# A change to a kernel

A Trainium2 kernel in raw Bass. Each change is traced through the code before it is run; then its result is given, and at the end why.

## The inputs

From the reference program:

~~~python
kernel_name = 'mk_prb_d4_jaxref_r8_e42a52'
~~~

The reference program's inputs, by name, type and shape:

~~~text
L0_attn_x: float32 [4, 512, 256]
L0_attn_A: float32 [256, 64]
L0_attn_B: float32 [256, 64]
L0_attn_C_w: float32 [256, 256]
L0_attn_C_b: float32 [256]
L0_attn_D_w: float32 [256, 256]
L0_attn_D_b: float32 [256]
L0_attn_log_delta: float32 [256]
L0_ffn_in_gamma: float32 [256]
L0_ffn_in_beta: float32 [256]
L0_ffn_agg_w: float32 [256, 256]
L0_ffn_agg_b: float32 [256]
L0_ffn_pn_gamma: float32 [256]
L0_ffn_pn_beta: float32 [256]
L0_ffn_d1_w: float32 [256, 1024]
L0_ffn_d1_b: float32 [1024]
L0_ffn_d2_w: float32 [1024, 256]
L0_ffn_d2_b: float32 [256]
L0_ffn_bc_w: float32 [256, 256]
L0_ffn_bc_b: float32 [256]
L0_ffn_gate_w: float32 [256, 256]
L0_ffn_gate_b: float32 [256]
L0_ffn_out_gamma: float32 [256]
L0_ffn_out_beta: float32 [256]
L1_ffn_gate_w: float32 [32, 256]
L1_ffn_gate_b: float32 [32]
L1_ffn_w_gate: float32 [32, 256, 128]
L1_ffn_b_gate: float32 [32, 128]
L1_ffn_w_up: float32 [32, 256, 128]
L1_ffn_b_up: float32 [32, 128]
L1_ffn_w_down: float32 [32, 128, 256]
L1_ffn_b_down: float32 [32, 256]
L2_attn_Wq: float32 [256, 1024]
L2_attn_Wk: float32 [256, 1024]
L2_attn_Wv: float32 [256, 2048]
L2_attn_Wg: float32 [256, 2048]
L2_attn_Ws: float32 [256, 1024]
L2_attn_Wo: float32 [2048, 256]
L2_attn_g_norm_weight: float32 [128]
L2_ffn_ln1_w: float32 [256]
L2_ffn_ln2_w: float32 [256]
L2_ffn_kv_d_w: float32 [256, 64]
L2_ffn_q_d_w: float32 [256, 64]
L2_ffn_k_u_w: float32 [64, 128]
L2_ffn_v_u_w: float32 [64, 256]
L2_ffn_q_u_w: float32 [64, 128]
L2_ffn_rope_k_w: float32 [256, 128]
L2_ffn_rope_q_w: float32 [64, 128]
L2_ffn_o_w: float32 [256, 256]
L2_ffn_sh_gate: float32 [256, 128]
L2_ffn_sh_up: float32 [256, 128]
L2_ffn_sh_down: float32 [128, 256]
L2_ffn_r_gate: float32 [7, 256, 128]
L2_ffn_r_up: float32 [7, 256, 128]
L2_ffn_r_down: float32 [7, 128, 256]
L2_ffn_router_w: float32 [256, 7]
L2_ffn_router_b: float32 [7]
L3_attn_qkv: float32 [256, 768]
L3_attn_o_proj: float32 [256, 256]
L3_attn_gamma: float32 [256]
L3_attn_beta: float32 [256]
L3_ffn_gate_w: float32 [256, 8]
L3_ffn_w0: float32 [8, 256, 512]
L3_ffn_w1: float32 [8, 256, 512]
L3_ffn_wo: float32 [8, 512, 256]
L3_ffn_decoder_segment_ids: int32 [4, 256]
L3_ffn_decoder_positions: int32 [4, 256]
~~~

## The kernel

This version passes the check below. Parts that the changes do not touch are left out, as marked.

~~~python
from contextlib import ExitStack
import numpy as np
import concourse.bass as bass
from concourse import mybir
F32 = mybir.dt.float32
ALU = mybir.AluOpType
ACT = mybir.ActivationFunctionType
AX = mybir.AxisListType
P = 128
B, T, D = 4, 512, 256
TOK = B * T
TILES = TOK // P
DC = D // P
GROUPS = TILES // 2
TB = T // P
# ... lines 16 to 23 left out
    def __init__(self, eng, sem, base=0, total=None):
        self.eng, self.sem, self.base, self.total, self.n = eng, sem, base, total, 0
# ... lines 26 to 34 left out
class Stage:
    def __init__(self, nc, keep, scope, name):
        self.nc, self.keep, self.scope, self.name = nc, keep, scope, name
    def sem(self, name):
        handle = self.nc.alloc_semaphore(name=f"{self.name}_{name}")
        self.keep.append(handle)
        return handle
    def sb(self, name, shape):
        return self.scope.enter_context(self.nc.sbuf_tensor(f"{self.name}_{name}", shape, F32))
    def sb_parts(self, name, shape):
        r = mybir.dt.float32r
        return Split(*(self.scope.enter_context(self.nc.sbuf_tensor(f"{self.name}_{name}_{x}", shape, r))
                       for x in ("hi", "lo")))
    def ps(self, name, shape):
        return self.scope.enter_context(self.nc.psum_tensor(f"{self.name}_{name}", shape, F32))
class Split:
    def __init__(self, hi, lo):
        self.hi, self.lo = hi, lo
# ... lines 53 to 56 left out
        ins = pe.matmul(out, a, b, start=start and k == 0, stop=stop and k == 2, **kw)
# ... lines 58 to 64 left out
def in_chunks(w):
    if len(w.shape) == 1:
        return w.rearrange("(c p) -> p c", p=P)
    return w.rearrange("(c p) n -> p c n", p=P)
# ... lines 69 to 75 left out
    sem = st.sem
# ... lines 77 to 79 left out
        def _(sp):
            sp.dma_start(core.consts[:], dram["consts"]).then_inc(consts_in, 16)
            for p in range(2):
                sp.dma_start(core.x[:, p::2, :], token_rows(dram["L0_attn_x"], p)).then_inc(x_in, 16)
            sp.wait_ge(consts_in, 16)
            sp.wait_ge(x_in, 32)
# ... lines 86 to 99 left out
def normalise(nc, st, core, src, tok_out, out_T, eps, rms=False, gain=None, shift=None, also_load=None):
    sem = st.sem
    raw = st.sb("raw", [P, TILES, 6])
    mean, var, rstd = (st.sb(n, [P, TILES]) for n in ("mean", "var", "rstd"))
    SLOTS = 4
    row = st.sb("row", [P, SLOTS, D])
    turned = st.ps("turned", [P, SLOTS, 512])
# ... lines 107 to 113 left out
        def _(sp):
            if gain is not None:
                sp.dma_start(gs[:, 0, :], in_chunks(gain), allow_slow_non_contiguous=True).then_inc(gain_in, 16)
            if shift is not None:
                sp.dma_start(gs[:, 1, :], in_chunks(shift), allow_slow_non_contiguous=True).then_inc(gain_in, 16)
            if also_load is not None:
                also_load(sp)
# ... lines 121 to 141 left out
        def _(pool):
            pool.wait_ge(dve_step, 9 if rms else 7)
            pool.tensor_tensor(rstd[:], var[:], core.consts[:, C_HALF:C_HALF + TILES],
                               ALU.pow).then_inc(rstd_ready, 1)
        @block.tensor
        def _(pe):
            with pe.Fori(0, TILES // SLOTS) as i:
                for j in range(SLOTS):
                    pe.wait_ge(rows_ready, SLOTS * i + j + 1)
                    for c in range(DC):
                        ins = pe.transpose(turned[:, j, c * P:(c + 1) * P], row[:, j, c * P:(c + 1) * P],
                                           core.ident)
                    ins.then_inc(rows_turned, 1)
# ... lines 155 to 175 left out
def layer0_mix(nc, st, core, dram, gsT, gateT, last_rows):
    sem = st.sem
    H = 1024
    HC = H // P
# ... lines 180 to 183 left out
    cols = st.sb("cols", [P, 5, DC])
# ... lines 185 to 192 left out
    tT, hT = st.sb("tT", [P, DC, B]), st.sb("hT", [P, HC, B])
# ... lines 194 to 290 left out
        def _(pool):
            for n in range(KS + 1):
                pool.wait_ge(s["dve_step"], n * TSTEPS + 8)
                pool.tensor_tensor(rstd[:], var[:], core.consts[0:B, C_HALF:C_HALF + 1],
                                   ALU.pow).then_inc(s["rstd_ready"], 1)
# ... lines 296 to 327 left out
            dve.tensor_copy(tT[:], pS[:, 0:DC * B].rearrange("p (c b) -> p c b", b=B)).then_inc(s["t_copied"], 1)
# ... lines 329 to 343 left out
                dve.tensor_copy(tT[:], pS[:, 0:DC * B].rearrange("p (c b) -> p c b", b=B)).then_inc(s["t_copied"], 1)
# ... lines 345 to 353 left out
            dve.tensor_copy(tT[:], pS[:, 0:DC * B].rearrange("p (c b) -> p c b", b=B)).then_inc(s["t_copied"], 1)
# ... lines 355 to 364 left out
def layer0_join(nc, st, core, dram, gsT, ffT):
    sem = st.sem
    y = core.xn
    SLOTS = 4
# ... lines 369 to 373 left out
    gb_in, slot_ready, slot_free, turned = (sem(n) for n in ("gb_in", "slot_ready", "slot_free", "turned"))
# ... lines 375 to 379 left out
        def _(sp):
            for k, n in enumerate(("L0_ffn_out_gamma", "L0_ffn_out_beta")):
                sp.dma_start(gb[:, k, :], on_all_partitions(dram[n], P)).then_inc(gb_in, 16)
        @block.gpsimd
        def _(pool):
            pool.wait_ge(dve_step, 7)
            pool.tensor_tensor(rstd[:], var[:], core.consts[:, C_HALF:C_HALF + TILES],
                               ALU.pow).then_inc(rstd_ready, 1)
            with pool.Fori(0, GROUPS) as g:
                wait_apart(pool, shifted, g + 1, pool_waited)
                x = core.x[:, bass.ds(2 * g, 2), :]
                pool.tensor_tensor(x, y[:, bass.ds(2 * g, 2), :], x, ALU.add)
        @block.scalar
        def _(act):
            act.preload_act_table(ACT.Copy)
            with act.Fori(0, TILES // SLOTS) as i:
                for j in range(SLOTS):
                    g, p = SLOTS // 2 * i + j // 2, j % 2
                    wait_apart(act, slot_free, SLOTS * i + j + 1, act_waited)
                    for c in range(DC):
                        act.activation(slot[:, j, c, :], col_group(gsT, g, p)[:, c, :], ACT.Copy,
                                       scale=core.ab_sum[:, c:c + 1])
                    act.activation(slot[:, j, DC:2 * DC, :], col_group(ffT, g, p), ACT.Copy).then_inc(slot_ready, 1)
        @block.tensor
        def _(pe):
            with pe.Fori(0, TILES // SLOTS) as i:
                for j in range(SLOTS):
                    pe.wait_ge(slot_ready, SLOTS * i + j + 1)
                    for k in range(2 * DC):
                        ins = pe.transpose(back[:, j, k * P:(k + 1) * P], slot[:, j, k, :], core.ident)
                    ins.then_inc(turned, 1)
# ... lines 411 to 437 left out
def layer1_attention(nc, st, core):
    sem = st.sem
# ... lines 440 to 443 left out
    inv, part = st.sb("inv", [P, 2, H2]), st.sb("part", [P, 2, H2, HD])
    ps = st.ps("scores", [P, 4, 2, DC, P])
    po = st.ps("out", [P, 2, 512])
    ones, keys_ready, vals_ready, scores_ready = (sem(n) for n in ("ones", "keys_ready", "vals_ready", "scores_ready"))
    exp_ready, masked, out_ready, inv_ready, scaled, tile_done = (sem(n) for n in (
        "exp_ready", "masked", "out_ready", "inv_ready", "scaled", "tile_done"))
# ... lines 450 to 452 left out
    with nc.Block() as block:
# ... lines 454 to 471 left out
            def scores(g, p, first=False):
                pe.wait_ge(keys_ready, 2 * g + p + 1)
                if not first:
                    pe.wait_ge(exp_ready, 2 * g + p)
                for h, (c, j) in enumerate(heads):
                    rows = keys[32 * j:32 * j + 32, p, c, :]
                    ins = pe.matmul(ps[:, j, p, c, :], rows, rows, start=True, stop=True)
                ins.then_inc(scores_ready, 1)
# ... lines 480 to 496 left out
        def _(act):
            act.preload_act_table(ACT.Exp)
            with act.Fori(0, GROUPS) as g:
                for p in range(2):
                    act.wait_ge(scores_ready, 2 * g + p + 3)
                    act.activation(e[:, p, :, :].rearrange("q (c j) k -> q j c k", c=DC), ps[:, :, p, :, :], ACT.Exp,
                                   scale=HD ** -0.5).then_inc(exp_ready, 1)
# ... lines 504 to 531 left out
def split(nc, st, src, dst):
    hi_ready = st.sem("hi_ready")
    with nc.Block() as block:
        @block.scalar
        def _(act):
            for b in range(B):
                cols = slice(b * T, (b + 1) * T)
                act.activation(dst.hi[:, :, cols], src[:, :, cols], ACT.Copy).then_inc(hi_ready, 1)
        @block.vector
        def _(dve):
            for b in range(B):
                cols = slice(b * T, (b + 1) * T)
                dve.wait_ge(hi_ready, b + 1)
                dve.tensor_tensor(dst.lo[:, :, cols], src[:, :, cols], dst.hi[:, :, cols].bitcast(F32), ALU.subtract)
def layer2_abc(nc, st, core, dram, a):
    sem = st.sem
    HP, DK, DV, NCH = 8, 64, 128, TB
    PV = 2 * DV
    PER = 2 * B
# ... lines 551 to 556 left out
    qT, kT, eT = (st.sb(n, [P, 2, T]) for n in ("qT", "kT", "eT"))
# ... lines 558 to 569 left out
    oT = st.sb("oT", [P, 2, T])
# ... lines 571 to 580 left out
    w_in, w_hi, w_split = [sem("w0_in"), sem("w1_in")], sem("w_hi"), sem("w_split")
# ... lines 582 to 585 left out
    def bank(name):
# ... lines 587 to 597 left out
    def load(sp, slot, hp):
        for k, n in enumerate(("Ws", "Wq", "Wk")):
            sp.dma_start(w_qks(w_raw, slot)[:, k, :, :], in_chunks(dram["L2_attn_" + n])[:, :, bass.ds(hp * P, P)]
                         ).then_inc(w_in[slot], 16)
        for k, n in enumerate(("Wv", "Wg")):
            sp.dma_start(w_vg(w_raw, slot)[:, k, :, :], in_chunks(dram["L2_attn_" + n])[:, :, bass.ds(hp * PV, PV)]
                         ).then_inc(w_in[slot], 16)
        sp.dma_start(w_o[:, slot, :, :], in_chunks(dram["L2_attn_Wo"])[:, bass.ds(hp * 2, 2), :]
                     ).then_inc(w_in[slot], 16)
# ... lines 607 to 618 left out
    with nc.Block() as block:
        @block.sync
        def _(sp):
            sp.dma_start(gnorm[:], dram["L2_attn_g_norm_weight"].unsqueeze(1),
                         allow_slow_non_contiguous=True).then_inc(s["once_in"], 16)
            for slot in range(2):
                load(sp, slot, slot)
            with sp.Fori(1, ROUNDS) as i:
                for slot in range(2):
                    sp.wait_ge(s["y_ready"], (i - 1) * PER + (slot + 1) * B)
                    load(sp, slot, i * 2 + slot)
# ... lines 630 to 655 left out
        def _(pe):
# ... lines 657 to 681 left out
            def project_tokens(name, half, u, k):
# ... lines 683 to 685 left out
                for t in range(2):
                    at = b * T + (2 * half + t) * P
# ... lines 688 to 693 left out
            def turn(fill, src, need, done, u):
                ring_free(fill, u)
                pe.wait_ge(s[need], u + 1)
                for t in range(NCH):
                    ins = pe.transpose(bank(fill)[:, t * P:(t + 1) * P], src[:, t * P:(t + 1) * P], core.ident)
                ins.then_inc(s[done], 1)
            def scores(u, k):
# ... lines 701 to 704 left out
                for c in range(NCH):
                    for h in range(2):
                        rows, cols = slice(DK * h, DK * h + DK), slice(c * P, (c + 1) * P)
# ... lines 708 to 732 left out
            def emit(u, k):
                slot = (k // B) % 2
                pe.wait_ge(s["oT_ready"], u + 1)
                for t in range(NCH):
                    for h in range(2):
                        cols = oT[:, h, :].rearrange("d (g q p) -> d g p q", q=P, p=2)[:, t // 2, t % 2, :]
# ... lines 739 to 758 left out
            def weights(u, k):
# ... lines 760 to 762 left out
                for c in range(NCH):
                    for h in range(2):
                        rows, cols = slice(DK * h, DK * h + DK), slice(c * P, (c + 1) * P)
# ... lines 766 to 792 left out
            def unit(u, k, first, last):
                kn = (k + 1) % PER
                def project(steps):
                    if not last:
                        part(steps, u + 1, kn)
# ... lines 798 to 939 left out
                dve.tensor_tensor(x, pyy, x, ALU.add).then_inc(s["y_added"], 1)
# ... lines 941 to 983 left out
class Attention2Weights:
    def __init__(self, st, dram):
# ... lines 986 to 991 left out
        self.loaded = st.sem("w2_loaded")
# ... lines 993 to 997 left out
        self.total = 16 * len(self.loads)
    def load(self, sp):
        for dst, src in self.loads:
            sp.dma_start(dst, src).then_inc(self.loaded, 16)
def layer2_attention(nc, st, core, dram, aT, w):
    sem = st.sem
    H, LAT, HD = 16, 64, 16
    G = 4 * B
    VW = HD + 1
# ... lines 1007 to 1016 left out
    turn = work[:, 0:4 * T].rearrange("q (i k t) -> q i k t", i=2, k=2)
    rot = work[:, 4 * T:8 * T].rearrange("q (i t) -> q i t", i=4)
    inv = work[:, 0:64].rearrange("q (i t h) -> q i t h", i=2, t=2)
    o = work[:, T:T + 2 * TB * D].rearrange("q (i t d) -> q i t d", i=2, t=TB)
    oT = work[:, 5 * T:9 * T].rearrange("q (i c t) -> q i c t", i=2, c=DC)
# ... lines 1022 to 1072 left out
    with nc.Block() as block:
        @block.tensor
        def _(pe):
# ... lines 1076 to 1080 left out
            def project(b):
# ... lines 1082 to 1087 left out
                for o_ in range(DC):
                    cols = slice(o_ * P, (o_ + 1) * P)
# ... lines 1090 to 1101 left out
                    for t in range(2):
                        at = (2 * o_ + t) * P
# ... lines 1104 to 1106 left out
            def scores(ps, g, k, n, i):
                (b, c, p), (q, k0, k1, at) = of(g), S_PIECES[k[1]][n]
                j = 2 * k[0] + i
                return pe.matmul(ps[:, i, at:at + k1 - k0], qm[strip(j), p, c, b * T + q * P:b * T + (q + 1) * P],
                                 keys[strip(j), p, c, b * T + k0:b * T + k1], start=(n == 0), stop=(k[1] > 0),
                                 skip_group_check=True)
            def turned(ps, g, k, n, i):
                (b, c, p), (kb, at) = of(g), T_PIECES[k[1]][n]
                j = 2 * k[0] + i
                return pe.matmul(ps[:, i, at:at + T - kb * P], keys[strip(j), p, c, b * T + kb * P:b * T + (kb + 1) * P],
                                 qm[strip(j), p, c, b * T + kb * P:(b + 1) * T], start=(n == 0), stop=True,
                                 skip_group_check=True)
            def fill(g, pair, k_s, k_t):
# ... lines 1120 to 1123 left out
                pt = free(("t", behind) + k_t) if with_t else None
# ... lines 1125 to 1130 left out
                if with_s and k_s[1] == 0:
                    for i in range(2):
                        last_s = pe.matmul(ps[:, i, :], mask[:, 0, :], mask[:, 1:5, :], start=False, stop=True,
                                           skip_group_check=True)
# ... lines 1135 to 1138 left out
            def values(g):
                b, c, p = of(g)
                po = free(("sums", g))[:, 0, :]
                for kb, done in ((0, 5), (1, 6), (3, 6), (2, 6)):
                    pe.wait_ge(s["masked"], 6 * g + done)
                    for j in range(4):
                        at = (8 * c + 2 * j + p) * VW
# ... lines 1146 to 1155 left out
            def back(b):
                pe.wait_ge(s["sums_copied"], 4 * (b + 1))
                for half in range(2):
                    ps = free(("back", b, half))
                    for t in range(2):
                        at = b * T + (2 * half + t) * P
# ... lines 1162 to 1171 left out
            def output(b):
                pe.wait_ge(s["oT_ready"], b + 1)
                py = free(("y", b)).rearrange("q i (k d) -> q (i k) d", d=D)
                for t in range(TB):
                    for c in range(DC):
                        cols = oT[:, b % 2, c, :].rearrange("d (g q p) -> d g p q", q=P, p=2)[:, t // 2, t % 2, :]
# ... lines 1178 to 1262 left out
        def _(dve):
            dve.wait_ge(w.loaded, w.total)
# ... lines 1265 to 1278 left out
            dve.wait_ge(s["zeros"], 2)
            def shift(g):
# ... lines 1281 to 1284 left out
            for g in range(G):
# ... lines 1286 to 1305 left out
                dve.tensor_tensor(top[:, :, 1:TB], top[:, :, 1:TB], past[:], ALU.max).then_inc(s["peaks_ready"], 1)
                dve.wait_ge(s["peaks_ready"], g + 1)
            shift(G - 1)
            def normalise_heads(b):
                for half in range(2):
# ... lines 1311 to 1313 left out
                    dve.reciprocal(inv[:, n % 2], ps[:, :, :, HD]).then_inc(s["inv_ready"], 1)
                    dve.wait_ge(s["inv_ready"], n + 1)
                    if b >= 2:
                        dve.wait_ge(s["o_turned"], b - 1)
                    dve.tensor_tensor(o[:, b % 2, 2 * half:2 * half + 2, :].rearrange("q t (h d) -> q t h d", d=HD),
                                      ps[:, :, :, 0:HD],
                                      inv[:, n % 2].unsqueeze(3).to_broadcast([P, 2, H, HD]), ALU.mult
                                      ).then_inc(s["o_ready"], 1)
            dve.wait_ge(s["sums_ready"], G)
            for b in range(B + 2):
                if b < B:
                    normalise_heads(b)
                if b >= 2:
                    dve.wait_ge(s["y_ready"], b - 1)
                    xn = core.xn[:, 4 * (b - 2):4 * (b - 2) + 4, :]
                    dve.tensor_tensor(xn, slot["y", b - 2].rearrange("q i (k d) -> q (i k) d", d=D), xn, ALU.add
                                      ).then_inc(s["y_added"], 1)
# ... lines 1331 to 1355 left out
def route(nc, st, core, spec, aT, cw, a, first_loads, first_hi, first_lo):
    sem = st.sem
    a_hi = sem("a_hi")
    R, K = spec.routed, spec.top
    E8 = max(R, 8)
    w, bias = st.sb("w", [P, DC, R]), st.sb("bias", [P, R])
    scores = st.sb("scores", [P, TILES, E8])
# ... lines 1363 to 1365 left out
    total = st.sb("total", [P, TILES])
    logits = st.ps("logits", [P, TILES, 32])
    w_in, products, step, act_done = sem("w_in"), sem("products"), sem("step"), sem("act_done")
# ... lines 1369 to 1376 left out
    with nc.Block() as block:
        @block.sync
        def _(sp):
            sp.dma_start(w[:], in_chunks(spec.router)).then_inc(w_in, 16)
            if spec.router_bias is not None:
                sp.dma_start(bias[:], on_all_partitions(spec.router_bias, P)).then_inc(w_in, 16)
            if spec.down_b is not None:
                sp.dma_start(db[:], spec.down_b).then_inc(w_in, 16)
            first_loads(sp)
        @block.tensor
        def _(pe):
            pe.wait_ge(w_in, n_in)
# ... lines 1389 to 1410 left out
        def _(pool):
            pool.wait_ge(a_hi, 1)
            pool.tensor_tensor(a.lo[:], aT[:], a.hi[:].bitcast(F32), ALU.subtract)
            first_lo(pool)
        @block.scalar
        def _(act):
            act.activation(a.hi[:], aT[:], ACT.Copy).then_inc(a_hi, 1)
            if spec.weigh == "sigmoid":
                act.wait_ge(step, 2)
                act.activation(scores[:, :, 0:R], scores[:, :, 0:R], ACT.Sigmoid).then_inc(act_done, 1)
            else:
                act.wait_ge(step, 2)
                act.activation(weight[:], weight[:], ACT.Exp).then_inc(act_done, 1)
            first_hi(act)
        @block.vector
        def _(dve):
            do = Steps(dve, step)
            dve.wait_ge(w_in, n_in)
# ... lines 1429 to 1439 left out
            for t in range(TILES):
                dve.max(top[:, t, :], scores[:, t, :]).then_inc(picked, 1)
# ... lines 1442 to 1466 left out
            if spec.down_b is not None:
                assert spec.factor != 1.0
                dve.sem_inc(at_score, 1)
# ... lines 1470 to 1477 left out
def experts(nc, st, core, spec, aT):
    sem = st.sem
    E = spec.experts
    I = spec.gate.shape[2]
    MC = I // P
    U = 4 if MC == 1 else 2
# ... lines 1484 to 1486 left out
    PER = BLOCKS * MC
    STEPS = U * PER
    LAG = 3 if spec.kind == "swiglu" else 2
    RING = 4
    GI, WC = DC * I, 2 * DC * I + MC * D
    PIECE = 768
# ... lines 1493 to 1503 left out
    w_in = [sem(f"w{u}_in") for u in range(U)]
# ... lines 1505 to 1511 left out
    def load(sp, u, e):
        for view, src, pattern in ((gate_w, spec.gate, "e (c p) i -> p (e c) i"),
                                   (up_w, spec.up, "e (c p) i -> p (e c) i"),
                                   (down_w, spec.down, "e (m p) d -> p (e m) d")):
            sp.dma_start(view(w_raw, u), src[bass.ds(e, 1)].rearrange(pattern, p=P)).then_inc(w_in[u], 16)
# ... lines 1517 to 1522 left out
    def first_hi(act):
        act.wait_ge(w_in[0], 48)
        for p in range(PIECES):
            cols = slice(p * PIECE, (p + 1) * PIECE)
            act.activation(w.hi[:, 0, cols], w_raw[:, 0, cols], ACT.Copy).then_inc(w_hi, 1)
    def rest_of_weights(pool, slot, p, n):
        cols = slice(p * PIECE, (p + 1) * PIECE)
# ... lines 1530 to 1538 left out
    py = st.ps("py", [P, 2, 4, D])
# ... lines 1540 to 1542 left out
    y_ready, y_taken = sem("y_ready"), sem("y_taken")
# ... lines 1544 to 1546 left out
    def piece_after(k):
        u, r = k // PER, k % PER
        first = LAG if U == 2 else 0
# ... lines 1550 to 1559 left out
    with nc.Block() as block:
        @block.sync
        def _(sp):
            def body(i, first, last):
                for u in range(U):
                    if not last:
                        sp.wait_ge(w_split, PIECES * U * i + PIECES * (u + 1))
                        load(sp, u, (i + 1) * U + u)
            rounds(sp, body)
        @block.tensor
        def _(pe):
            pe.sem_inc(y_ready, RING)
# ... lines 1572 to 1583 left out
            def down(i, k):
# ... lines 1585 to 1588 left out
                for q in range(4):
                    cols = hidden.view(lambda t: t[:, k % RING, :].rearrange(
# ... lines 1591 to 1593 left out
                ins.then_inc(y_ready, 1)
# ... lines 1595 to 1603 left out
        def _(act):
            act.preload_act_table(ACT.Silu)
            if swiglu:
                act.wait_ge(bias_in, 32)
                act.sem_inc(u_taken, 2)
            else:
                act.sem_inc(g_taken, 2)
            def split_hidden(i, k):
                act.wait_ge(raw_ready, i * STEPS + k + 3)
                act.activation(hidden.hi[:, k % RING, :], raw[:, k % 2, :], ACT.Copy).then_inc(hi_ready, 1)
            def split_weights(i, k, first):
                u, p = piece_after(k)
                cols = slice(p * PIECE, (p + 1) * PIECE)
                act.wait_ge(w_in[u], 48 * i + 48 * (2 if u == 0 else 1))
                if not (first and u):
                    act.wait_ge(y_ready, i * STEPS + (k // PER - U + 2) * PER + RING)
                act.activation(w.hi[:, u, cols], w_raw[:, u, cols], ACT.Copy).then_inc(w_hi, 1)
            def body(i, first, last):
                for k in range(STEPS):
                    n = i * STEPS + k
                    act.wait_ge(raw_ready, n + 1)
                    if swiglu:
                        wait_apart(act, u_ready, n + 1, act_waited)
                        act.activation(up[:, k % 2, :], pu[:, k % 2, :], ACT.Identity,
                                       bias=bu[:, bass.ds(i * U + k // PER, 1)]).then_inc(u_taken, 1)
                        act.wait_ge(g_taken, n + 3)
                        act.activation(silu[:, k % 2, :], gate[:, k % 2, :], ACT.Silu,
                                       scale=spec.alpha).then_inc(silu_ready, 1)
# ... lines 1632 to 1653 left out
        def _(dve):
            dve.sem_inc(y_taken, 2)
            dve.sem_inc(raw_ready, 2)
            dve.sem_inc(hidden_ready, 2)
            if swiglu:
                dve.sem_inc(g_taken, 2)
# ... lines 1660 to 1680 left out
            def rest_of_hidden(i, k):
                dve.wait_ge(y_ready, i * STEPS + k + 1)
# ... lines 1683 to 1685 left out
            def weigh(i, nb):
                u, tb = nb // BLOCKS, nb % BLOCKS
                dve.wait_ge(y_ready, i * STEPS + MC * (nb + 1) + RING)
# ... lines 1689 to 1707 left out
class Routed:
    def __init__(self, nc, st, dram, layer, spec):
        self.spec = spec
        self.E, self.I = spec.routed, spec.gate.shape[2]
# ... lines 1712 to 1718 left out
        self.loaded, self.cleared = st.sem("loaded"), st.sem("cleared")
        self.total = 16 * 3 * self.E
    def load(self, sp):
        for e in range(self.E):
            for to, src, chunks in ((self.gate, self.spec.gate, DC), (self.up, self.spec.up, DC),
                                    (self.down, self.spec.down, self.MC)):
                sp.dma_start(to[:, e, :].rearrange("p (c n) -> p c n", c=chunks),
                             src[e].rearrange("(c p) n -> p c n", p=P)).then_inc(self.loaded, 16)
def routed_experts(nc, st, core, r, aT):
    sem = st.sem
    spec, E, K, I, MC, NB = r.spec, r.E, r.spec.top, r.I, r.MC, r.blocks
# ... lines 1730 to 1732 left out
    scores, top = st.sb("scores", [P, TILES, E8]), st.sb("top", [P, TILES, 8])
    which = st.scope.enter_context(nc.sbuf_tensor(st.name + "_which", [P, TILES, 8], u32))
    weight, total = st.sb("weight", [P, TILES, K]), st.sb("total", [P, TILES])
    hit, member = st.sb("hit", [P, K, TILES, E]), st.sb("member", [P, TILES, E])
    at, mine = st.sb("at", [P, TILES, E]), st.sb("mine", [P, TILES, E])
# ... lines 1738 to 1744 left out
    zeros = st.sb("zeros", [P, 2 * D])
    RING = 4
# ... lines 1747 to 1753 left out
    px, ph, py = st.ps("px", [P, 512]), st.ps("ph", [P, 512]), st.ps("py", [P, 2, 512])
# ... lines 1755 to 1762 left out
    with nc.Block() as block:
        @block.sync
        def _(sp):
            sp.dma_start(w[:], in_chunks(spec.router)).then_inc(s["w_in"], 16)
# ... lines 1767 to 1783 left out
        def _(pool):
            pool.memset(zeros[:], 0.0).then_inc(s["zeros_ready"], 1)
# ... lines 1786 to 1788 left out
            for t in range(TILES):
                for k in range(K):
                    pool.indirect_dma_start(r.xs[:, :], bass.IndirectOffsetOnAxis(ap=row_of[:, k, t:t + 1], axis=0),
                                            core.xn[:, t, :], None).then_inc(s["scattered"], 16)
# ... lines 1793 to 1803 left out
        def _(pe):
            pe.wait_ge(s["w_in"], 16)
# ... lines 1806 to 1822 left out
            pe.wait_ge(r.loaded, r.total)
# ... lines 1824 to 1854 left out
            def down(b, e):
# ... lines 1856 to 1861 left out
                ins.then_inc(s["y_ready"], 1)
# ... lines 1863 to 1878 left out
        def _(act):
            act.wait_ge(s["step"], 2)
            act.activation(weight[:], weight[:], ACT.Exp).then_inc(s["act_done"], 1)
# ... lines 1882 to 1888 left out
            def copy_y(b):
                act.wait_ge(s["y_ready"], b + 1)
                if b >= RING:
                    act.wait_ge(stored[b % RING], 16 * (b // RING))
                act.activation(yb[:, b % RING, :], py[:, b % 2, 0:D], ACT.Copy).then_inc(s["y_copied"], 1)
# ... lines 1894 to 1905 left out
        def _(dve):
# ... lines 1907 to 1909 left out
            for t in range(TILES):
                dve.max(top[:, t, :], scores[:, t, :]).then_inc(s["picked"], 1)
            for t in range(TILES):
                dve.wait_ge(s["picked"], t + 1)
                dve.max_index(which[:, t, :], top[:, t, :], scores[:, t, :]).then_inc(s["picked"], 1)
# ... lines 1915 to 1923 left out
            dve.sem_inc(s["members"], 1)
# ... lines 1925 to 1950 left out
                if b >= 2:
                    dve.wait_ge(s["h_turned"], b - 1)
                dve.tensor_tensor(h[:, b % 2, :], pu[:, b % 2, 0:I], silu[:, b % 2, :], ALU.mult
                                  ).then_inc(s["h_ready"], 1)
            def copy_h(b):
                dve.wait_ge(s["h_turned"], b + 1)
                if b >= 2:
                    dve.wait_ge(s["y_ready"], b - 1)
                dve.tensor_copy(hT[:, b % 2], ph[:, 0:MC * P].rearrange("p (m q) -> p m q", m=MC)
                                ).then_inc(s["h_copied"], 1)
            for b in range(NB + 1):
                if b >= 1:
                    copy_h(b - 1)
                if b < NB:
                    hide(b)
            for t in range(TILES):
                for k in range(K):
                    n = K * t + k
                    dve.wait_ge(fetched[n % GR], 16 * (n // GR + 1))
                    if k:
                        dve.wait_ge(s["added"], n)
# ... lines 1972 to 2101 stand in the diff
        core, used = Core(), []
        def resident(name, shape):
            return keep.enter_context(nc.sbuf_tensor(name, shape, F32))
        core.x, core.xn = resident("x", [P, TILES, D]), resident("xn", [P, TILES, D])
        core.consts = resident("consts", [P, C_END])
        core.ab_sum, core.bcT = resident("ab_sum", [P, DC]), resident("bcT", [P, DC, B])
        core.ident = core.consts[:, C_ID:C_ID + P]
        core.tri = core.consts[:, C_TRI:C_TRI + P]
        core.neg = core.consts[:, C_NEG:C_NEG + P]
        core.blk = core.consts[:, C_BLK:C_BLK + P]
        def run(name, f, *args, **kw):
            with ExitStack() as scope:
                f(nc, Stage(nc, used, scope, name), core, *args, **kw)
        def channel_major(scope, layer):
            return scope.enter_context(nc.sbuf_tensor(f"{layer}_xnT", [P, DC, TOK], F32))
        run("s", setup, dram)
        if 0 in LAYERS:
            with ExitStack() as scope:
                st = Stage(nc, used, scope, "l0")
                core.xnT = channel_major(scope, "l0")
                run("n0", normalise, core.x, core.xn, core.xnT, 1e-5)
                gsT, gateT, last_rows = st.sb("gsT", [P, DC, TOK]), st.sb("gateT", [P, DC, TOK]), st.sb("last", [B, D])
# ... lines 2124 to 2131 left out
        if 2 in LAYERS:
            release(nc, used)
            with ExitStack() as scope:
                a = Stage(nc, used, scope, "l2").sb_parts("xnT", [P, DC, TOK])
                with ExitStack() as inner:
                    xnT = channel_major(inner, "l2")
                    run("n2", normalise, core.x, core.xn, xnT, 1e-5)
                    split(nc, Stage(nc, used, inner, "s2"), xnT, a)
                run("a2", layer2_abc, dram, a)
            with ExitStack() as scope:
                st = Stage(nc, used, scope, "l2")
                aT = st.sb("aT", [P, DC, TOK])
                with ExitStack() as inner:
                    w2 = Attention2Weights(Stage(nc, used, inner, "b2"), dram)
                    run("r2", normalise, core.xn, None, aT, 1e-5, rms=True, gain=dram["L2_ffn_ln1_w"], also_load=w2.load)
                    run("b2", layer2_attention, dram, aT, w2)
                run("q2", normalise, core.xn, None, aT, 1e-5, rms=True, gain=dram["L2_ffn_ln2_w"])
                run("f2", experts, layer2_spec(dram), aT)
        if 3 in LAYERS:
            release(nc, used)
            with ExitStack() as scope:
                xnT = channel_major(scope, "l3")
                r3 = Routed(nc, Stage(nc, used, scope, "f3"), dram, "l3", layer3_spec(dram))
# ... lines 2155 to 2163 stand in the diff
            @block.sync
            def _(sp):
                for p in range(2):
                    sp.dma_start(token_rows(out, p), core.x[:, p::2, :]).then_inc(stored, 16)
                sp.wait_ge(stored, 32)
def constants():
    c = np.zeros((P, C_END), np.float32)
    i = np.arange(P)
    c[:, C_ID:C_ID + P] = np.eye(P)
    c[:, C_TRI:C_TRI + P] = i[None, :] >= i[:, None]
    c[:, C_NEG:C_NEG + P] = np.where(i[None, :] > i[:, None], NEG, 0.0)
    c[:, C_BLK:C_BLK + P] = i[None, :] // 32 == i[:, None] // 32
    for p in range(2):
        c[:, C_EVEN + p] = (i // 16) % 2 == p
        c[:, C_KEYS + p] = 0.25 * c[:, C_EVEN + p]
        c[:, C_SPARE + p] = np.where(i % 32 == 16 * (1 - p), -1.0, 0.0)
    c[:, C_HALF:C_HALF + TILES] = -0.5
    c[:, C_ONE] = 1.0
    c[:, C_LEVELS:C_LEVELS + TILES] = P * np.arange(TILES)
    c[:, C_BLOCKS:C_BLOCKS + 96] = np.arange(96)
    c[:, C_COUNT:C_COUNT + 32] = np.arange(32)
    half = 4
    inv = 1.0 / 10000.0 ** (np.arange(0, 8, 2, dtype=np.float32) / np.float32(8))
    angle = np.arange(T, dtype=np.float32)[None, :] * inv.astype(np.float32)[:, None]
    cos, sin = np.ones((P, T), np.float32), np.zeros((P, T), np.float32)
    for q in range(P):
        r = q % 16 - 8
        if r >= 0:
            cos[q] = np.cos(angle[r % half])
            sin[q] = np.sin(angle[r % half]) * (-1.0 if r < half else 1.0)
    return c, np.stack([cos, sin])
def lay_out(inputs):
    a = {n: np.ascontiguousarray(v) for n, v in inputs.items() if not n.startswith("L3_ffn_decoder")}
    a["consts"], a["rope"] = constants()
    a["C_wT"] = np.ascontiguousarray(a.pop("L0_attn_C_w").T)
    a["D_wT"] = np.ascontiguousarray(a.pop("L0_attn_D_w").T)
    a["L1_gate_wT"] = np.ascontiguousarray(a.pop("L1_ffn_gate_w").T)
    for n in ("b_gate", "b_up"):
# ... lines 2202 to 2207 stand in the diff
        z = np.zeros_like(w)
        return np.concatenate([w, z] if first else [z, w], axis=2).reshape(w.shape[0], -1)
    def turned(w):
        w = w.reshape(w.shape[0], nh, 2, rd // 2)[:, :, ::-1]
        return np.ascontiguousarray(w).reshape(w.shape[0], -1)
    for q in "kq":
        up, rope = a.pop("L2_ffn_%s_u_w" % q), a.pop("L2_ffn_rope_%s_w" % q)
        a["L2_%s_turned" % q] = slots(turned(rope), False)
        if q == "k":
            a["L2_k_plain"], a["L2_k_rope"] = slots(up, True), slots(rope, False)
        else:
            both = [w.reshape(w.shape[0], nh, rd) for w in (up, rope)]
            a["L2_q_both"] = np.concatenate(both, axis=2).reshape(up.shape[0], -1)
    a["L2_o_cpjd"] = np.ascontiguousarray(a.pop("L2_ffn_o_w").reshape(2, 4, 2, 16, D).transpose(0, 2, 1, 3, 4)).reshape(D, D)
    a["L2_kvq_d"] = np.concatenate([a.pop("L2_ffn_kv_d_w"), a.pop("L2_ffn_q_d_w")], axis=1)
    return a
def kernel(**inputs):
    import concourse.bacc as bacc
    from concourse.bass_utils import run_bass_kernel_spmd
    nc = bacc.Bacc("TRN2", target_bir_lowering=False, num_devices=1)
    arrays = lay_out(inputs)
    dram = {n: nc.dram_tensor(n + "_dram", a.shape, mybir.dt.from_np(a.dtype), kind="ExternalInput").ap()
# ... lines 2230 to 2234 left out
~~~

## The check

Each version is built for the chip and then run in the instruction-level simulator with its race detector on. The run must end, and the outputs must be finite and agree with the reference within bounds. A version can fail by a data race, a semaphore race, a deadlock, NaN or inf, wrong values, a read of memory that it has not written, or a refusal by the build. The simulator fills memory that was never written with NaN and refuses most reads of bytes that still belong to an earlier tile.

## Change 1, to the kernel above

~~~diff
--- before.py
+++ after.py
@@ -1972,130 +1972,184 @@
                     dve.scalar_tensor_tensor(out=core.x[:, t, :], in0=back[:, n % GR, :], scalar=weight[:, t, k:k + 1],
                                              in1=core.x[:, t, :], op0=ALU.mult, op1=ALU.add).then_inc(s["added"], 1)
 QB_ORDER = (3, 2, 1, 0)
-def layer3_attention(nc, st, core, dram, aT):
+class Attention3Weights:
+    def __init__(self, st, dram):
+        self.dram = dram
+        self.qkvT, self.o = st.sb("qkvT", [P, 3 * DC, D]), st.sb("o_w", [P, DC, D])
+        self.loaded = st.sem("loaded")
+    def load(self, sp):
+        sp.dma_start(self.qkvT[:], in_chunks(self.dram["L3_qkvT"])).then_inc(self.loaded, 16)
+        sp.dma_start(self.o[:], in_chunks(self.dram["L3_attn_o_proj"])).then_inc(self.loaded, 16)
+def layer3_attention(nc, st, core, weights, aT):
     sem = st.sem
     SCALE = D ** -0.5
-    w, wo = st.sb("w", [P, DC, 3 * D]), st.sb("wo", [P, DC, D])
-    here = st.sb("here", [P, DC, T])
-    qT, kT, v = st.sb("qT", [P, DC, T]), st.sb("kT", [P, DC, T]), st.sb("v", [P, TB, D])
+    qk, vo = st.sb("qk", [P, DC, D]), st.sb("vo", [P, DC, D])
+    tT, v = st.sb("tT", [P, DC, T]), st.sb("v", [P, 2, TB, D])
     pr, prT = st.sb("pr", [P, TB, T]), st.sb("prT", [P, TB, T])
-    oT = st.sb("oT", [P, DC, T])
-    nmax, total, inv = (st.sb(n, [P, TB]) for n in ("nmax", "total", "inv"))
-    pa = st.ps("pa", [P, 4, T])
-    pv = st.ps("pv", [P, TB, D])
-    pw = st.ps("pw", [P, 2, T])
-    (w_in, here_ready, qk_ready, q_copied, k_copied, v_ready, v_copied, scores_ready, score_masked, max_ready,
-     exp_ready, inv_ready, prob_ready, turned, turned_copied, o_ready, o_copied, y_ready, y_added, x_residual) = (
-        sem(n) for n in ("w_in here_ready qk_ready q_copied k_copied v_ready v_copied scores_ready score_masked "
-                         "max_ready exp_ready inv_ready prob_ready turned turned_copied o_ready o_copied y_ready "
-                         "y_added x_residual").split())
-    poT = pv[:].rearrange("d (c h) n -> d c (h n)", c=DC)
-    py = pw[:].rearrange("q b (k n) -> q (b k) n", n=D)
+    nmax, total, inv = (st.sb(n, [P, 2, TB]) for n in ("nmax", "total", "inv"))
+    pt, pw = st.ps("pt", [P, DC, T]), st.ps("pw", [P, T])
+    pv, ps = st.ps("pv", [P, TB, D]), st.ps("ps", [P, 3, T])
+    at = {3: (0, 0), 2: (1, 0), 1: (2, 0), 0: (2, 2 * P)}
+    names = ("w_ready qk_copied vo_copied t_ready t_copied v_ready v_copied scores_ready score_masked max_ready "
+             "exp_ready inv_ready prob_ready turned turned_copied zeros o_ready x_ready y_added").split()
+    s = {n: sem(n) for n in names}
+    def score(q, first=0):
+        bank, col = at[q]
+        return ps[:, bank, col + first:col + (q + 1) * P]
+    def turned_to(k):
+        return (pw[:, 0:T], pt[:, 0, 0:3 * P], pt[:, 1, 0:2 * P], pt[:, 1, 2 * P:3 * P])[k]
     with nc.Block() as block:
-        @block.sync
-        def _(sp):
-            sp.dma_start(w[:], in_chunks(dram["L3_attn_qkv"])).then_inc(w_in, 16)
-            sp.dma_start(wo[:], in_chunks(dram["L3_attn_o_proj"])).then_inc(w_in, 16)
         @block.gpsimd
         def _(pool):
-            with pool.Fori(0, B) as b:
-                pool.wait_ge(v_copied, b + 1)
-                pool.tensor_copy(here[:], aT[:, :, bass.ds(b * T, T)]).then_inc(here_ready, 1)
-                for k, q in enumerate(QB_ORDER):
-                    n = (q + 1) * P
-                    pool.wait_ge(inv_ready, TB * b + k + 1)
-                    pool.tensor_tensor(pr[:, q, 0:n], pr[:, q, 0:n], inv[:, q:q + 1].to_broadcast([P, n]),
-                                       ALU.mult).then_inc(prob_ready, 1)
+            for k in (1, 3):
+                pool.memset(prT[:, k, (k - 1) * P:k * P], 0.0).then_inc(s["zeros"], 1)
+            for b in range(B):
+                x, xn = core.x[:, 4 * b:4 * b + 4, :], core.xn[:, 4 * b:4 * b + 4, :]
+                pool.tensor_tensor(x, x, xn, ALU.add).then_inc(s["x_ready"], 1)
         @block.tensor
         def _(pe):
-            pe.wait_ge(w_in, 32)
-            with pe.Fori(0, B) as b:
-                pe.wait_ge(here_ready, b + 1)
-                for o in range(4):
+            pe.wait_ge(weights.loaded, 32)
+            for out, left, right in ((pt, weights.qkvT[:, 0:DC], weights.qkvT[:, DC:2 * DC]),
+                                     (pv, weights.qkvT[:, 2 * DC:3 * DC], weights.o)):
+                for c in range(DC):
+                    for k in range(DC):
+                        ins = pe.matmul(out[:, c, 0:D], left[:, k, c * P:(c + 1) * P], right[:, k, :],
+                                        start=(k == 0), stop=(k == DC - 1))
+                ins.then_inc(s["w_ready"], 1)
+            def project(b):
+                here = aT[:, :, b * T:(b + 1) * T]
+                pe.wait_ge(s["qk_copied"], 1)
+                if b >= 2:
+                    pe.wait_ge(s["turned_copied"], 3 * (b - 1))
+                for o in range(DC):
                     for c in range(DC):
-                        ins = pe.matmul(pa[:, o, :], w[:, c, o * P:(o + 1) * P], here[:, c, :],
+                        ins = pe.matmul(pt[:, o, :], qk[:, c, o * P:(o + 1) * P], here[:, c, :],
                                         start=(c == 0), stop=(c == DC - 1))
-                ins.then_inc(qk_ready, 1)
+                ins.then_inc(s["t_ready"], 1)
+                pe.wait_ge(s["vo_copied"], 1)
+                if b >= 1:
+                    pe.wait_ge(s["v_copied"], b)
+                if b >= 2:
+                    pe.wait_ge(s["y_added"], b - 1)
                 for t in range(TB):
                     for c in range(DC):
-                        ins = pe.matmul(pv[:, t, :], here[:, c, t * P:(t + 1) * P], w[:, c, 2 * D:3 * D],
+                        ins = pe.matmul(pv[:, t, :], here[:, c, t * P:(t + 1) * P], vo[:, c, :],
                                         start=(c == 0), stop=(c == DC - 1))
-                ins.then_inc(v_ready, 1)
-                pe.wait_ge(q_copied, b + 1)
-                pe.wait_ge(k_copied, b + 1)
+                ins.then_inc(s["v_ready"], 1)
+            def scores(b):
+                here = aT[:, :, b * T:(b + 1) * T]
+                pe.wait_ge(s["t_copied"], b + 1)
+                if b >= 1:
+                    pe.wait_ge(s["exp_ready"], TB * b)
                 for q in QB_ORDER:
-                    n = (q + 1) * P
                     for c in range(DC):
-                        ins = pe.matmul(pa[:, q, 0:n], qT[:, c, q * P:(q + 1) * P], kT[:, c, 0:n],
+                        ins = pe.matmul(score(q), tT[:, c, q * P:(q + 1) * P], here[:, c, 0:(q + 1) * P],
                                         start=(c == 0), stop=(c == DC - 1))
-                    ins.then_inc(scores_ready, 1)
-                pe.wait_ge(prob_ready, TB * (b + 1))
-                pe.wait_ge(y_added, b + 1)
+                    ins.then_inc(s["scores_ready"], 1)
+            def turn(b):
+                pe.wait_ge(s["prob_ready"], TB * (b + 1))
+                if b >= 1:
+                    pe.wait_ge(s["turned_copied"], 3 * b)
+                pe.wait_ge(s["t_copied"], min(b + 2, B))
                 for k in range(TB):
-                    if k >= 2:
-                        pe.wait_ge(turned_copied, TB * b + k - 1)
                     for q in range(k, TB):
-                        ins = pe.transpose(pw[:, k % 2, q * P:(q + 1) * P], pr[:, q, k * P:(k + 1) * P], core.ident)
-                    ins.then_inc(turned, 1)
-                pe.wait_ge(v_copied, b + 2)
-                for k in range(TB):
-                    pe.wait_ge(turned_copied, TB * b + k + 1)
-                    for c in range(DC):
-                        ins = pe.matmul(poT[:, c, k * P:T], v[:, k, c * P:(c + 1) * P], prT[:, k, k * P:T],
-                                        start=(k == 0), stop=(k == TB - 1), skip_group_check=True)
-                ins.then_inc(o_ready, 1)
-                pe.wait_ge(o_copied, b + 1)
+                        ins = pe.transpose(turned_to(k)[:, (q - k) * P:(q - k + 1) * P], pr[:, q, k * P:(k + 1) * P],
+                                           core.ident)
+                    if k != 2:
+                        ins.then_inc(s["turned"], 1)
+            def out(b):
+                pe.wait_ge(s["zeros"], 2)
+                pe.wait_ge(s["turned_copied"], 3 * (b + 1))
+                pe.wait_ge(s["v_copied"], min(b + 2, B))
+                if b >= 1:
+                    pe.wait_ge(s["y_added"], b)
                 for t in range(TB):
-                    for c in range(DC):
-                        cols = oT[:, c, :].rearrange("d (g q p) -> d g p q", q=P, p=2)[:, t // 2, t % 2, :]
-                        ins = pe.matmul(py[:, t, :], cols, wo[:, c, :], start=(c == 0), stop=(c == DC - 1))
-                ins.then_inc(y_ready, 1)
+                    for k in range(2 * (t // 2) + 2):
+                        cols = prT[:, k, :].rearrange("k (g q p) -> k g p q", q=P, p=2)[:, t // 2, t % 2, :]
+                        ins = pe.matmul(pv[:, t, :], cols, v[:, b % 2, k, :], start=(k == 0),
+                                        stop=(k == 2 * (t // 2) + 1))
+                ins.then_inc(s["o_ready"], 1)
+            project(0)
+            scores(0)
+            for b in range(B):
+                if b + 1 < B:
+                    project(b + 1)
+                turn(b)
+                if b + 1 < B:
+                    scores(b + 1)
+                out(b)
         @block.scalar
         def _(act):
             act.preload_act_table(ACT.Exp)
-            act.sem_inc(v_copied, 1)
-            with act.Fori(0, B) as b:
-                act.wait_ge(qk_ready, b + 1)
-                act.activation(qT[:], pa[:, 0:2, :], ACT.Copy, scale=SCALE).then_inc(q_copied, 1)
-                act.wait_ge(v_ready, b + 1)
-                act.activation(v[:], pv[:], ACT.Copy).then_inc(v_copied, 1)
+            def copy_t(b):
+                act.wait_ge(s["t_ready"], b + 1)
+                if b >= 1:
+                    act.wait_ge(s["scores_ready"], TB * b)
+                act.activation(tT[:], pt[:], ACT.Copy).then_inc(s["t_copied"], 1)
+            def exps(b):
+                if b >= 1:
+                    act.wait_ge(s["turned"], 3 * b)
                 for k, q in enumerate(QB_ORDER):
-                    n = (q + 1) * P
-                    act.wait_ge(max_ready, TB * b + k + 1)
-                    act.activation(pr[:, q, 0:n], pa[:, q, 0:n], ACT.Exp, bias=nmax[:, q:q + 1],
-                                   accum_out=total[:, q:q + 1]).then_inc(exp_ready, 1)
-                for k in range(1, TB, 2):
-                    act.wait_ge(turned, TB * b + k + 1)
-                    act.wait_ge(turned_copied, TB * b + k)
-                    act.activation(prT[:, k, k * P:T], pw[:, k % 2, k * P:T], ACT.Copy).then_inc(turned_copied, 1)
-                act.wait_ge(o_ready, b + 1)
-                act.activation(oT[:], poT, ACT.Copy).then_inc(o_copied, 1)
+                    act.wait_ge(s["max_ready"], TB * b + k + 1)
+                    act.activation(pr[:, q, 0:(q + 1) * P], score(q), ACT.Exp, bias=nmax[:, b % 2, q:q + 1],
+                                   accum_out=total[:, b % 2, q:q + 1]).then_inc(s["exp_ready"], 1)
+            act.wait_ge(s["w_ready"], 1)
+            act.activation(qk[:], pt[:, :, 0:D], ACT.Copy, scale=SCALE).then_inc(s["qk_copied"], 1)
+            copy_t(0)
+            exps(0)
+            for b in range(B):
+                if b + 1 < B:
+                    copy_t(b + 1)
+                act.wait_ge(s["turned"], 3 * b + 1)
+                if b >= 1:
+                    act.wait_ge(s["o_ready"], b)
+                act.activation(prT[:, 0, :], turned_to(0), ACT.Copy).then_inc(s["turned_copied"], 1)
+                if b + 1 < B:
+                    exps(b + 1)
         @block.vector
         def _(dve):
-            dve.sem_inc(y_added, 1)
-            with dve.Fori(0, B) as b:
-                dve.wait_ge(qk_ready, b + 1)
-                dve.tensor_copy(kT[:], pa[:, 2:4, :]).then_inc(k_copied, 1)
+            dve.wait_ge(s["w_ready"], 2)
+            dve.tensor_copy(vo[:], pv[:, 0:DC, :]).then_inc(s["vo_copied"], 1)
+            def copy_v(b):
+                dve.wait_ge(s["v_ready"], b + 1)
+                if b >= 2:
+                    dve.wait_ge(s["o_ready"], b - 1)
+                dve.tensor_copy(v[:, b % 2], pv[:]).then_inc(s["v_copied"], 1)
+            def maxima(b):
                 for k, q in enumerate(QB_ORDER):
-                    n = (q + 1) * P
-                    dve.wait_ge(scores_ready, TB * b + k + 1)
-                    dve.tensor_tensor(pa[:, q, q * P:n], pa[:, q, q * P:n], core.neg, ALU.add).then_inc(score_masked, 1)
-                    dve.wait_ge(score_masked, TB * b + k + 1)
-                    dve.tensor_reduce(nmax[:, q:q + 1], pa[:, q, 0:n], AX.X, ALU.max, negate=True
-                                      ).then_inc(max_ready, 1)
+                    dve.wait_ge(s["scores_ready"], TB * b + k + 1)
+                    dve.tensor_tensor(score(q, q * P), score(q, q * P), core.neg, ALU.add
+                                      ).then_inc(s["score_masked"], 1)
+                    dve.wait_ge(s["score_masked"], TB * b + k + 1)
+                    dve.tensor_reduce(nmax[:, b % 2, q:q + 1], score(q), AX.X, ALU.max, negate=True
+                                      ).then_inc(s["max_ready"], 1)
+            def shares(b):
                 for k, q in enumerate(QB_ORDER):
-                    dve.wait_ge(exp_ready, TB * b + k + 1)
-                    dve.reciprocal(inv[:, q:q + 1], total[:, q:q + 1]).then_inc(inv_ready, 1)
-                x, xn = core.x[:, bass.ds(4 * b, 4), :], core.xn[:, bass.ds(4 * b, 4), :]
-                dve.tensor_tensor(x, x, xn, ALU.add).then_inc(x_residual, 1)
-                for k in range(0, TB, 2):
-                    dve.wait_ge(turned, TB * b + k + 1)
-                    if k:
-                        dve.wait_ge(turned_copied, TB * b + k)
-                    dve.tensor_copy(prT[:, k, k * P:T], pw[:, k % 2, k * P:T]).then_inc(turned_copied, 1)
-                dve.wait_ge(x_residual, b + 1)
-                dve.wait_ge(y_ready, b + 1)
-                dve.tensor_tensor(x, py, x, ALU.add).then_inc(y_added, 1)
+                    dve.wait_ge(s["exp_ready"], TB * b + k + 1)
+                    dve.reciprocal(inv[:, b % 2, q:q + 1], total[:, b % 2, q:q + 1]).then_inc(s["inv_ready"], 1)
+                    dve.wait_ge(s["inv_ready"], TB * b + k + 1)
+                    dve.tensor_scalar(pr[:, q, 0:(q + 1) * P], pr[:, q, 0:(q + 1) * P], inv[:, b % 2, q:q + 1], None,
+                                      ALU.mult).then_inc(s["prob_ready"], 1)
+            copy_v(0)
+            maxima(0)
+            shares(0)
+            for b in range(B):
+                if b + 1 < B:
+                    copy_v(b + 1)
+                dve.wait_ge(s["turned"], 3 * b + 2)
+                if b >= 1:
+                    dve.wait_ge(s["o_ready"], b)
+                dve.tensor_copy(prT[:, 1, P:T], turned_to(1)).then_inc(s["turned_copied"], 1)
+                dve.wait_ge(s["turned"], 3 * b + 3)
+                dve.tensor_copy(prT[:, 2, 2 * P:T], turned_to(2))
+                dve.tensor_copy(prT[:, 3, 3 * P:T], turned_to(3)).then_inc(s["turned_copied"], 1)
+                if b + 1 < B:
+                    maxima(b + 1)
+                    shares(b + 1)
+                dve.wait_ge(s["x_ready"], b + 1)
+                dve.wait_ge(s["o_ready"], b + 1)
+                x = core.x[:, 4 * b:4 * b + 4, :]
+                dve.tensor_tensor(x, pv[:], x, ALU.add).then_inc(s["y_added"], 1)
 LAYERS = (0, 1, 2, 3)
 def build(nc, dram, out):
     with ExitStack() as keep:
@@ -2155,9 +2209,10 @@
                 run("n3", normalise, core.x, core.xn, xnT, 1e-5, also_load=r3.load)
                 with ExitStack() as inner:
                     aT = Stage(nc, used, inner, "l3").sb("aT", [P, DC, TOK])
+                    w3 = Attention3Weights(Stage(nc, used, inner, "a3"), dram)
                     run("r3", normalise, core.xn, None, aT, 1e-5, gain=dram["L3_attn_gamma"],
-                        shift=dram["L3_attn_beta"])
-                    run("a3", layer3_attention, dram, aT)
+                        shift=dram["L3_attn_beta"], also_load=w3.load)
+                    run("a3", layer3_attention, w3, aT)
                 run("f3", routed_experts, r3, xnT)
         stored = nc.alloc_semaphore(name="stored")
         with nc.Block() as block:
@@ -2202,6 +2257,7 @@
         a["L1_%sT" % n] = np.ascontiguousarray(a.pop("L1_ffn_" + n).T)
     for n in ("gate", "up", "down"):
         a["L2_" + n] = np.concatenate([a.pop("L2_ffn_r_" + n), a.pop("L2_ffn_sh_" + n)[None]])
+    a["L3_qkvT"] = np.ascontiguousarray(a.pop("L3_attn_qkv").T)
     nh, rd = 16, 8
     def slots(w, first):
         w = w.reshape(w.shape[0], nh, rd)
~~~

### Trace

1. Hunks in order.
 - `Attention3Weights` is new: SBUF `qkvT` [128,6,256] and `o_w` [128,2,256], semaphore `loaded`, two DMAs.
 - `layer3_attention` buffers: `qk`, `vo`, `tT`, a two-slot `v`, `pr`, `prT`, and two-slot `nmax`/`total`/`inv`. PSUM is `pt` 2 banks, `pw` 1, `pv` 2, `ps` 3, with `at` placing the score blocks.
 - Pool: two memsets of `prT`, then the residual add into `core.x`.
 - PE: weight products, then `project`, `scores`, `turn`, `out`. ACT: `copy_t`, `exps`, `prT` 0. DVE: `copy_v`, `maxima`, `shares`, `prT` 1 to 3, and the sum into `x`.
 - `build`: `w3` is created before `r3` and loaded through `also_load`. `lay_out`: `L3_qkvT` replaces `L3_attn_qkv`.

2. Are the new weights written before the first read? `L3_qkvT` is [768,256], so `in_chunks` gives [128,6,256], the shape of `qkvT`. `o_proj` gives [128,2,256]. Two DMAs add 32, and PE opens with `pe.wait_ge(weights.loaded, 32)`. The stage name "a3" is used twice, but `a3_qkvT`, `a3_o_w` and `a3_loaded` match no later name. Closed.

3. Space. PSUM is 2+1+2+3 = 8 banks, which just fits. The old SBUF buffers came to 6+2+4+8+4+8+8+4 = 44 KiB per partition. The new ones are 6+2+2+2+4+8+8+8 = 40 KiB. During `r3` only 8 KiB of that is present. Semaphores: 20 before, 19 plus `loaded` now.

4. Is the algebra right? With e the projected feature, `pt[:, c, 0:D]` sums Wq[d,e]·Wk[d',e] over e, so `qk` is Wq·Wkᵀ with `SCALE` applied. `project` forms t[d',token], and the score contracts tT with `here`. `vo` is Wv·Wo, so `out` directly gives the projected output. The two products in `pv` lie in one bank, but the c=0 group ends before c=1 starts, so clearing the written-bits loses nothing. The values hold.

5. Are unwritten bytes of `prT` read? For t=0,1 `out` uses k=0,1 on queries 0:256. Key block 1 has 0:128 zeroed and 128:512 copied. For t=2,3 it uses k=0..3 on 256:512: block 2 is copied from 256, and block 3 has 256:384 zeroed and 384:512 copied. `pe.wait_ge(s["zeros"], 2)` covers the memsets. No gap.

6. `pt` reuse. `project(1)` overwrites t(0) after `scores(0)` has waited for `t_copied` 1. `turn(0)` waits for `t_copied` 2 before writing transposes there. `project(2)` waits for `turned_copied` 3, which is all three increments of trip 0. Trip 1's copies cannot add early, because `turn(1)` comes later on PE. At b=3, `turn` waits for `t_copied` 4 and `turned_copied` 9. ACT and DVE both increment `turned_copied`, yet each wait names the full total, so no mixture meets it. Blocks 2 and 3 share `pt` bank 1, and `if k != 2` withholds the increment until both are written. Closed.

7. `pv` reuse. `project(0)` waits for `vo_copied` 1. `project(1)` waits for `v_copied` 1. `out(0)` waits for `v_copied` 2. `project(2)` waits for `y_added` 1. `out(3)` waits for `v_copied` 4 and `y_added` 3. Every writer follows the previous reader.

8. Can the engines lock? At b=0, DVE runs `copy_v(1)`, the copies, `maxima(1)` and `shares(1)`, then waits for `o_ready` 1. `scores(1)` needs `t_copied` 2 and `exp_ready` 4, and `out(0)` needs `turned_copied` 3 and `v_copied` 2; all of these come earlier. `exps(1)` needs `turned` 3. PE then reaches `project(2)`, whose `y_added` 1 needs only `out(0)`. Trip b=1 repeats this with `copy_v(2)` needing `o_ready` 1. At b=3 nothing is projected, and `turn(3)` needs `prob_ready` 16. It ends.

9. SBUF slots. `exps(b)` waits for `turned` 3b before overwriting `pr`. `copy_t(b)` waits for `scores_ready` 4b before `tT`. `copy_v(2)` waits for `o_ready` 1 before slot 0. `prT` copies wait for `o_ready` b. `inv` is read after `dve.wait_ge(s["inv_ready"], ...)`. The residual goes through `x_ready`. These close.

10. The score banks remain. `at = {3: (0, 0), 2: (1, 0), 1: (2, 0), 0: (2, 2 * P)}` puts block 1 in `ps` bank 2, columns 0:256, and block 0 in the same bank, columns 256:384. The previous `pa` gave each block its own bank. Is each bank used by one engine at a time?
 - First trip, PE against DVE: PE finishes q=1 and raises `scores_ready` to 3, then goes straight to q=0 in bank 2 with no wait. DVE at k=2 waits only for 3, then adds `core.neg` into block 1 in bank 2. Nothing makes that add wait for the q=0 matmuls.
 - First trip, DVE against ACT: after reducing q=1, DVE raises `max_ready` to 3. ACT may then read block 1 for `ACT.Exp`. DVE goes on to k=3, waits only for `scores_ready` 4 (PE's), and writes the mask into block 0, bank 2. No line waits for `exp_ready` 3.
 - Later trips: at b=3, scores 15 and 16 and `max_ready` 15 stand in the same relation.

11. Do disjoint columns excuse it? The Trainium skill's PSUM page says that two different engines on the same bank and quadrant collide even at disjoint columns, ACT with DVE included, and that the hardware does not arbitrate. All accesses span 128 partitions, so quadrants do not separate them.

12. Does timing separate them? PE may well finish q=0 while DVE is still on q=3. The second pair is tighter: the exp of block 1 and the mask of block 0 are released by nearly the same event, and an ACT queue behind on q=3 and q=2 only shifts the exp onto the mask or the reduce of block 0. No semaphore orders the pair on any trip.

13. Weighing: numbers, shapes, slots and waits hold elsewhere. The fault is the shared `ps` bank 2, where ACT, DVE and PE accesses are unordered. The forecast is a PSUM bank conflict, reported as a data race in the first batch. What doubt remains lies in whether the checker counts disjoint columns of one bank.

Verdict before the run: it fails with a data race (chance of passing: 23 in 100).

### Result

The version failed with a data race.

~~~text
PsumBankConflict: PSUM bank conflict (core 0): DVE READ(a3_ps) and the earlier PE WRITE(a3_ps) both use PSUM bank 7, partitions 0-31, and nothing orders them: the earlier instruction is PE instruction #10702 and engine DVE is only synchronized with PE instructions through #10700.
Prior Instruction I-18505 :  PE Matmult out=[dt.float32@a3_ps_set+1280:[[1536, 128], [1, 128]]] in=[dt.float32@l3_aT_set+2048:[[4096, 128], [1, 128]], dt.float32@a3_tT_set+512:[[1024, 128], [1, 128]]] start_tensor_calc=False stop_tensor_calc=True tile_size=(128, 128) tile_position=(0, 0)  update:S[a3_scores_ready]++1
Current Instruction I-18776 : DVE TensorTensor wait:S[a3_scores_ready]>=3 out=[dt.float32@a3_ps_set+1152:[[1536, 128], [1, 128]]] in=[dt.float32@a3_ps_set+1152:[[1536, 128], [1, 128]], dt.float32@consts_set+256:[[679, 128], [1, 128]]] op=AluOpType.add  update:S[a3_score_masked]++1
~~~

## Trying a fix

Step 10 found this: PE #10702 writes block 0 at `a3_ps`+1280, the DVE add of `core.neg` uses block 1 at +1152, and `scores_ready` 3 covers only #10700. `at` is at fault; the blocks need separate banks. `pw` can take block 0 after its transposes are copied.

~~~diff
--- before.py
+++ after.py
@@ -1990,11 +1990,9 @@
     pt, pw = st.ps("pt", [P, DC, T]), st.ps("pw", [P, T])
     pv, ps = st.ps("pv", [P, TB, D]), st.ps("ps", [P, 3, T])
-    at = {3: (0, 0), 2: (1, 0), 1: (2, 0), 0: (2, 2 * P)}
     names = ("w_ready qk_copied vo_copied t_ready t_copied v_ready v_copied scores_ready score_masked max_ready "
              "exp_ready inv_ready prob_ready turned turned_copied zeros o_ready x_ready y_added").split()
     s = {n: sem(n) for n in names}
     def score(q, first=0):
-        bank, col = at[q]
-        return ps[:, bank, col + first:col + (q + 1) * P]
+        return pw[:, first:P] if q == 0 else ps[:, 3 - q, first:(q + 1) * P]
     def turned_to(k):
         return (pw[:, 0:T], pt[:, 0, 0:3 * P], pt[:, 1, 0:2 * P], pt[:, 1, 2 * P:3 * P])[k]
@@ -2042,4 +2040,5 @@
                 if b >= 1:
                     pe.wait_ge(s["exp_ready"], TB * b)
+                    pe.wait_ge(s["turned_copied"], 3 * b)
                 for q in QB_ORDER:
                     for c in range(DC):
~~~

Each score block now has its own bank, and PSUM stays at 8 banks. The risk is the reuse of `pw`: `scores(b)` waits for `turned_copied` 3b, and `turn(b)` waits for `prob_ready`, which follows the exp of block 0. The copies behind the new wait need only `turn(b-1)`, `project(b)` and `out(b-2)`, all earlier on PE, so no cycle appears. An unrelated hidden fault remains possible. Chance of passing: 88 in 100.

The patched version passed the check.

The run confirms that the separate bank removes the conflict and that no other fault stops the check; the patched version was not run on a chip. The patch cures the fault but orders more than needed: only block 0 uses `pw`, yet the wait also holds blocks 3, 2 and 1. That gives up their overlap with the copies. The forecast's "need only" omits `scores(b-1)`, for which `copy_t(b)` waits and which is also earlier on PE. For `b >= 2` it also omits Pool's `x_ready`, for which the add ahead of DVE's copies waits; Pool waits for nothing in this block, so there is still no cycle.

## Why change 1 failed

The deciding rule, from the Trainium skill's PSUM page, goes by bank and 32-partition quadrant, whatever the columns. Before the change `pa = st.ps("pa", [P, 4, T])` gave every block a bank of its own.

On a chip the pair would be harmful when it overlaps in time: the page gives `PSUM_COLLISION`, wrong reads and dropped writes. DVE's work on blocks 3 and 2 may delay it past the matmuls, so how often it overlaps is not run.

The trace in hindsight. Step 10 decided it: it named the very pair in the message. One sentence of it is too wide: "No line waits for `exp_ready` 3" overlooks `shares(0)`, which waits for it at k=2, but only after `maxima(0)` has masked and reduced block 0, so the pair stays unordered as the step says. The result settles the doubt left in step 13: the checker does count disjoint columns of one bank. Step 12's guess at timing did not matter, since the checker asks for ordering. In step 8, "needs only `out(0)`" is too narrow: the add behind `y_added` 1 also waits for `x_ready` 1 and follows `maxima(1)` and `shares(1)` on DVE. None of these waits for `project(2)`, so the step's conclusion holds. The second pair of step 10, ACT's exp of block 1 against DVE's mask of block 0, is not in the message and was not tested alone; it likely would be refused too. The patched version does not have it, since block 0 lies in `pw`.

To carry over. When a change packs several blocks into one PSUM bank, list every engine that touches each block and check that waits order any two accesses by different engines that share a bank and quadrant; disjoint columns do not separate them.
